# A change to a kernel

A Trainium2 kernel in Tile for eight cores. Each change is traced through the code before it is run; then its result is given, and at the end why.

## The inputs

From the reference program:

~~~python
kernel_name = 'mk_decoder_postln_d1_seqx_r8_d3d1ed'
~~~

The reference program's inputs, by name, type and shape, before any split over the cores:

~~~text
x: bfloat16 [64, 64, 256]
ctx_2048: bfloat16 [64, 64, 256]
L0_attn_qkv_w: bfloat16 [768, 256]
L0_attn_qkv_b: bfloat16 [768]
L0_attn_out_w: bfloat16 [256, 256]
L0_attn_out_b: bfloat16 [256]
L0_attn_alibi_slopes: bfloat16 [16]
L0_xattn_Wh: bfloat16 [2, 128, 128]
L0_xattn_wg_w: bfloat16 [256, 256]
L0_xattn_wo_w: bfloat16 [256, 256]
L0_xattn_gn_gamma: bfloat16 [256]
L0_xattn_gn_beta: bfloat16 [256]
L0_ffn_gate_w: bfloat16 [64, 256]
L0_ffn_experts_w1: bfloat16 [64, 176, 256]
L0_ffn_experts_w2: bfloat16 [64, 256, 176]
L0_ffn_shared_gate_up: bfloat16 [704, 256]
L0_ffn_shared_down: bfloat16 [256, 352]
~~~

## The kernel

This version passes the check below. Parts that the changes do not touch are left out, as marked.

~~~python
import contextlib
import math
import ml_dtypes
import numpy as np
import concourse.bass as bass
import concourse.tile as tile
from concourse import mybir
from concourse.libnrt import ArmIdentity, get_dma_mask_from_physical
AXES = ("core_a", "core_b", "hbm")
BF = mybir.dt.bfloat16
F32 = mybir.dt.float32
ALU = mybir.AluOpType
ACT = mybir.ActivationFunctionType
AX = mybir.AxisListType
NEG = -1.0e9
def input_shard_spec():
    return {
        "x": (AXES, None, None),
        "ctx_2048": (AXES, None, None),
        "L0_ffn_experts_w1": (AXES, None, None),
        "L0_ffn_experts_w2": (AXES, None, None),
    }
def _tables():
# ... lines 24 to 33 left out
    on = np.zeros((128, 2, 32))
# ... lines 35 to 55 left out
    par = (p // 16) % 2
# ... lines 57 to 60 left out
    D = np.where(expo[None] <= 0, gam[:, None, None] ** expo[None], 0.0)
    D = D / np.sqrt(D.sum(-1))[:, None, :] / math.sqrt(128.0)
# ... lines 63 to 70 left out
        res.append((np.concatenate(parts, axis=1).astype(dt), offs))
    return res
def kernel(tc, ins, outs):
    nc = tc.nc
    out = outs[0]
    GROUPS = [list(range(8))]
    tabs = _tables()
    dram = [nc.inline_tensor(tb, name="tbl%d" % i) for i, (tb, _) in enumerate(tabs)]
    with contextlib.ExitStack() as outer:
# ... lines 80 to 82 left out
        ep = early.enter_context(tc.sbuf_pool(name="early", bufs=1))
        pp = early.enter_context(tc.psum_pool(name="ps", bufs=6))
        pwp = early.enter_context(tc.psum_pool(name="pw", bufs=1))
        def ps(dt=F32):
            return pp.tile([128, 512 if dt == F32 else 1024], dt, name="ps", tag="ps")
        def pw(dt=F32):
            return pwp.tile([128, 2, 512 if dt == F32 else 1024], dt, name="pw", tag="pw")
        nc.scalar.preload_act_table_set("natural_log_exp_and_others")
        wall = cp.tile([128, 8, 5888], BF, name="wall")
        sall = cp.tile([128, 8, 64], F32, name="sall")
        x_sb = ep.tile([128, 4, 256], BF, name="x_sb", tag="g7")
        nc.sync.dma_start(out=x_sb[:], in_=ins["x"][:, :, :].rearrange("b (s t) d -> (b s) t d", t=4))
        Ts = [(cp if i in (0, 2) else ep).tile([128, tb.shape[1]], BF if i < 3 else F32, name="T%d" % i) for i, (tb, _) in enumerate(tabs)]
        TO = {n: (i, a, b) for i, (_, o) in enumerate(tabs) for n, (a, b) in o.items()}
        def tb_(n):
            i, a, b = TO[n]
            return Ts[i][:, a:b]
        nc.scalar.dma_start(out=Ts[0][:], in_=dram[0][:, :])
        wqkv = ep.tile([128, 6, 256], BF, name="wqkv", tag="g12")
        nc.sync.dma_start(out=wqkv[:], in_=ins["L0_attn_qkv_w"][:, :].rearrange("(c p) h -> p c h", p=128))
        slop = ep.tile([128, 16], BF, name="slop")
        nc.scalar.dma_start(out=slop[:], in_=ins["L0_attn_alibi_slopes"][:].rearrange("(o n) -> o n", o=1).broadcast_to([128, 16]))
        rows = ep.tile([6, 128], BF, name="rows")
        nc.scalar.dma_start(out=rows[:], in_=ins["L0_attn_qkv_b"][:].rearrange("(m p) -> m p", p=128))
        nc.sync.dma_start(out=Ts[3][:], in_=dram[3][:, :])
        orow = ep.tile([1, 256], BF, name="orow")
        nc.sync.dma_start(out=orow[:], in_=ins["L0_attn_out_b"][:].rearrange("(o n) -> o n", o=1))
        w1a = ep.tile([128, 8, 256], BF, name="w1a", tag="g4")
        w1b = ep.tile([96, 4, 256], BF, name="w1b")
# ... lines 112 to 115 left out
        w2n = ep.tile([128, 2, 8, 176], BF, name="w2n", tag="g6")
# ... lines 117 to 119 left out
        outw = ep.tile([128, 2, 256], BF, name="outw")
        nc.sync.dma_start(out=outw[:], in_=ins["L0_attn_out_w"][:, :].rearrange("(c p) h -> p c h", p=128))
        ctx_sb = ep.tile([128, 4, 256], BF, name="ctx_sb")
        nc.sync.dma_start(out=ctx_sb[:], in_=ins["ctx_2048"][:, :, :].rearrange("(t b) s d -> (b s) t d", b=2))
        wh = ep.tile([128, 2, 128], BF, name="wh")
        nc.sync.dma_start(out=wh[:], in_=ins["L0_xattn_Wh"][:, :, :].rearrange("h d e -> d h e"))
        wg = ep.tile([128, 2, 256], BF, name="wg")
        nc.sync.dma_start(out=wg[:], in_=ins["L0_xattn_wg_w"][:, :].rearrange("(c p) h -> p c h", p=128))
        wo = ep.tile([128, 2, 256], BF, name="wo")
        nc.sync.dma_start(out=wo[:], in_=ins["L0_xattn_wo_w"][:, :].rearrange("(c p) h -> p c h", p=128))
        gnb = ep.tile([128, 2, 256], BF, name="gnb")
        nc.sync.dma_start(out=gnb[:, 0, :], in_=ins["L0_xattn_gn_gamma"][:].rearrange("(o n) -> o n", o=1).broadcast_to([128, 256]))
        nc.sync.dma_start(out=gnb[:, 1, :], in_=ins["L0_xattn_gn_beta"][:].rearrange("(o n) -> o n", o=1).broadcast_to([128, 256]))
        gate = ep.tile([64, 256], BF, name="gate")
        nc.sync.dma_start(out=gate[:], in_=ins["L0_ffn_gate_w"][:, :])
        sgu = ep.tile([128, 2, 3, 256], BF, name="sgu")
# ... lines 136 to 139 left out
        sdn = ep.tile([128, 2, 352], BF, name="sdn")
        nc.sync.dma_start(out=sdn[:], in_=ins["L0_ffn_shared_down"][:, :].rearrange("(c p) i -> p c i", p=128))
        nc.sync.dma_start(out=Ts[2][:], in_=dram[2][:, :])
        ident = tb_("ident")
        ones = cp.tile([1, 128], BF, name="ones")
        nc.vector.memset(ones[:], 1.0)
        onec = cp.tile([128, 1], BF, name="onec")
        nc.vector.memset(onec[:], 1.0)
        vP = ep.tile([128, 4, 8, 64], BF, name="vP", tag="g5")
        nc.gpsimd.memset(vP[:], 0.0)
        eps = cp.tile([128, 2], F32, name="eps")
        nc.gpsimd.memset(eps[:, 0:1], 1e-5)
        nc.gpsimd.memset(eps[:, 1:2], 1e-3)
        ev = [0]
        def evac(out_ap, in_ap, eng=None):
            ev[0] += 1
            e = eng or ("v" if ev[0] % 2 else "s")
            if e == "v":
                nc.vector.tensor_copy(out_ap, in_ap)
            else:
                nc.scalar.copy(out_ap, in_ap)
        def trans(dst, s):
            np_ = s.shape[0]
            nc.tensor.transpose(dst, s, ident[0:np_, 0:np_])
        order = contextlib.ExitStack()
        order.enter_context(tc.manual_schedule(engines={mybir.EngineType.PE}))
        warm = ep.tile([128, 512], BF, name="warm", tag="g2")
        nc.gpsimd.memset(warm[:], 0.0)
        wt = pw()
        for _ in range(7):
            nc.tensor.matmul(wt[:, 0], lhsT=warm[:, 0:128], rhs=warm[:], start=True, stop=True)
        xT = ep.tile([128, 2, 512], BF, name="xT", tag="g8")
        for c in range(2):
            t = ps(BF)
            for tt in range(4):
                trans(t[:, tt * 128:(tt + 1) * 128], x_sb[:, tt, c * 128:(c + 1) * 128])
            evac(xT[:, c].rearrange("p (n t) -> p t n", t=4), t[:, 0:512].rearrange("p (t n) -> p t n", t=4), "vs"[c])
        wqT = ep.tile([128, 2, 6, 128], BF, name="wqT", tag="g14")
        for mp in range(3):
            t = ps(BF)
            tv = t[:, 0:512].rearrange("p (c m n) -> p c m n", c=2, m=2)
            for m2 in range(2):
                for c in range(2):
                    trans(tv[:, c, m2], wqkv[:, mp * 2 + m2, c * 128:(c + 1) * 128])
            evac(wqT[:, :, mp * 2:mp * 2 + 2, :], tv, "vsv"[mp])
        t = ps(BF)
        trans(t[:, 0:6], rows[0:6, :])
        bcol = ep.tile([128, 6], F32, name="bcol")
        nc.vector.tensor_copy(bcol[:], t[:, 0:6])
        bvc = ep.tile([128, 2], BF, name="bvc")
        nc.vector.tensor_copy(bvc[:], t[:, 4:6])
        qbs = ep.tile([128, 2, 2], F32, name="qbs")
        nc.vector.tensor_tensor(qbs[:], bcol[:, 0:2].unsqueeze(2).to_broadcast([128, 2, 2]),
                                tb_("par").unsqueeze(1).to_broadcast([128, 2, 2]), ALU.mult)
        qE = ep.tile([128, 2, 8, 2, 64], BF, name="qE", tag="g3")
        kT = ep.tile([128, 2, 512], BF, name="kT", tag="g11")
        par = tb_("par")
        for which in range(2):
            for c in range(2):
                m = which * 2 + c
                t = ps()
                for hc in range(2):
                    nc.tensor.matmul(t[:], lhsT=wqT[:, hc, m, :], rhs=xT[:, hc, :], start=hc == 0, stop=hc == 1)
                tv = t[:].rearrange("p (b q) -> p b q", b=8)
                if which == 0:
                    nc.vector.tensor_scalar(qE[:, c, :, 0, :], tv, bcol[:, c:c + 1], par[:, 0:1], ALU.add, ALU.mult)
                    nc.scalar.activation(qE[:, c, :, 1, :], tv, ACT.Identity, bias=qbs[:, c, 1:2], scale=par[:, 1:2])
                elif c == 0:
                    nc.vector.tensor_scalar(kT[:, c, :], t[:], bcol[:, 2:3], None, ALU.add)
                else:
                    nc.scalar.activation(kT[:, c, :], t[:], ACT.Identity, bias=bcol[:, 3:4])
        wmine = cp.tile([128, 4, 1472], BF, name="wmine", tag="g0")
        nc.gpsimd.memset(wmine[:, :, 1216:1472], 0.0)
        def weights1(g, e_):
            m2 = slice(2 * g, 2 * g + 2)
            t = pw(BF)
            for hc in range(2):
                for a in range(4):
                    trans(t[:, hc, a * 128:(a + 1) * 128], w1a[:, 4 * g + a, hc * 128:(hc + 1) * 128])
                for m in range(2):
                    trans(t[:, hc, 512 + m * 96:608 + m * 96], w1b[:, 2 * g + m, hc * 128:(hc + 1) * 128])
            for hc in range(2):
                evac(wmine[:, m2, hc * 352:hc * 352 + 256], t[:, hc, 0:512].rearrange("p (m n) -> p m n", m=2), e_[hc])
                evac(wmine[:, m2, hc * 352 + 256:hc * 352 + 352], t[:, hc, 512:704].rearrange("p (m n) -> p m n", m=2), e_[hc])
        def weights2(g, e_):
            m2 = slice(2 * g, 2 * g + 2)
            t = pw(BF)
            for a in range(4):
                for c in range(2):
                    trans(t[:, 0, (a * 2 + c) * 128:(a * 2 + c + 1) * 128], w2n[:, c, 4 * g + a, 0:128])
            for m in range(2):
                for c in range(2):
                    for e2 in range(2):
                        nc.tensor.transpose(t[64 * e2:64 * e2 + 48, 1, m * 256 + c * 128:m * 256 + (c + 1) * 128], w2n[:, c, 4 * g + 2 * m + e2, 128:176],
                                            ident, tile_position=(0, 64 * e2))
            evac(wmine[:, m2, 704:1216], t[:, 0].rearrange("p (m n) -> p m n", m=2), e_[0])
            for e2 in range(2):
                P = slice(64 * e2, 64 * e2 + 48)
                evac(wmine[P, m2, 1216:1472], t[P, 1, 0:512].rearrange("p (m n) -> p m n", m=2), e_[1])
        biasS = ep.tile([128, 4, 2, 64], BF, name="biasS")
        biasT = ep.tile([128, 4, 2, 2, 64], BF, name="biasT")
        tmpS = ep.tile([128, 4, 2, 64], F32, name="tmpS", tag="g13")
        tmpT = ep.tile([128, 4, 2, 2, 64], F32, name="tmpT", tag="g1")
        slv = slop[:].rearrange("p (c j r) -> p j c r", c=2, j=4)
        with tc.high_priority():
            for pr in range(2):
                P = slice(64 * pr, 64 * pr + 64)
                nc.vector.tensor_tensor(tmpS[P], slv[P, :, :, pr].unsqueeze(3).to_broadcast([64, 4, 2, 64]),
                                        tb_("relS")[P].unsqueeze(1).unsqueeze(1).to_broadcast([64, 4, 2, 64]), ALU.mult)
            nc.vector.tensor_tensor(biasS[:], tmpS[:], tb_("negS").unsqueeze(1).unsqueeze(1).to_broadcast([128, 4, 2, 64]), ALU.add)
# ... lines 250 to 254 left out
        mneg = ep.tile([128, 4, 2, 8], BF, name="mneg")
        def scores(bh):
            tv = []
            for jj in range(4):
                tv.append(ps()[:].rearrange("p (c b k) -> p c b k", c=2, b=4))
                nc.tensor.matmul(tv[jj], lhsT=ident, rhs=biasS[:, jj, :, :].unsqueeze(2).to_broadcast([128, 2, 4, 64]), start=True, stop=False, skip_group_check=True)
            for c in range(2):
                for b4 in range(4):
                    b = bh * 4 + b4
                    for jj in range(4):
                        rp = slice(32 * jj, 32 * jj + 32)
                        nc.tensor.matmul(tv[jj][:, c, b4, :], lhsT=qE[rp, c, b].rearrange("p r q -> p (r q)"), rhs=kT[rp, c, b * 64:(b + 1) * 64],
                                         start=False, stop=True, skip_group_check=True, tile_position=(32 * jj, 0))
            for jj in range(4):
                nc.vector.tensor_reduce(mneg[:, jj, :, bh * 4:(bh + 1) * 4], tv[jj], axis=AX.X, op=ALU.max, negate=True)
        PT = ep.tile([128, 4, 2, 2, 2, 2, 64], BF, name="PT", tag="g2")
        selm = tb_("selm").rearrange("p (j f n) -> p j f n", j=4, f=2)
        def scores_t(hf):
            tt_ = []
            for jj in range(4):
                tt_.append(ps())
                nc.tensor.matmul(tt_[jj][:].rearrange("p (c b n) -> p c b n", c=2, b=2), lhsT=ident,
                                 rhs=biasT[:, jj, :, :, :].rearrange("p c r q -> p c (r q)").unsqueeze(2).to_broadcast([128, 2, 2, 128]),
                                 start=True, stop=False, skip_group_check=True)
            for c in range(2):
                for b2 in range(2):
                    for bp in range(2):
                        b = hf * 4 + b2 * 2 + bp
                        for jj in range(4):
                            rp = slice(32 * jj, 32 * jj + 32)
                            o = tt_[jj][64 * bp:64 * bp + 64, (c * 2 + b2) * 128:(c * 2 + b2 + 1) * 128]
                            nc.tensor.matmul(o, lhsT=kT[rp, c, b * 64:(b + 1) * 64], rhs=qE[rp, c, b].rearrange("p r q -> p (r q)"),
                                             start=False, stop=False, skip_group_check=True, tile_position=(32 * jj, 64 * bp))
            return tt_
        def soft(hf, tt_):
            for jj in range(4):
                nc.tensor.matmul(tt_[jj][:], lhsT=selm[0:64, jj, hf, :], rhs=Rm[:].rearrange("p f n -> p (f n)"), start=False, stop=True, skip_group_check=True)
                nc.scalar.activation(PT[:, jj, hf].rearrange("p c b r q -> p (c b r q)"), tt_[jj][:], ACT.Exp)
        weights1(0, "ss")
        scores(0)
        weights2(0, "ss")
        scores(1)
        y = cp.tile([128, 4, 256], BF, name="y")
        cctx = tc.collective(replica_groups=GROUPS, shared_outs=[wall[:], sall[:]], sems=3)
        cc = cctx.__enter__()
        cc.remote_dma_broadcast_einops(wall[:, :, 0:2944], wmine[:, 0:2, :].rearrange("p m n -> p (m n)"), remote_sem=cc.sems[0], repeat="R p f -> S p R f")
        cc.wait_inc(cc.sems[0], 16, acquire=[wall[:, :, 0:2944]])
        wqv = wqT[:].rearrange("p c m n -> p c (m n)")
        t = pw()
        for tt in range(4):
            for hc in range(2):
                nc.tensor.matmul(t[:, tt // 2, (tt % 2) * 256:(tt % 2 + 1) * 256], lhsT=xT[:, hc, tt * 128:(tt + 1) * 128], rhs=wqv[:, hc, 512:768],
                                 start=tt % 2 == 0 and hc == 0, stop=hc == 1, skip_group_check=True)
        tv = t[:].rearrange("p a (b j r d) -> p a b j r d", b=2, r=2, d=16)
        vv = vP[:].rearrange("p (a b) j (r e d) -> p a b j r e d", a=2, r=2, e=2)
        for r_ in range(2):
            for a_ in range(2):
                nc.scalar.copy(vv[:, a_, :, :, r_, r_, :], tv[:, a_, :, :, r_, :])
        owT = ep.tile([128, 2, 256], BF, name="owT")
        t = ps(BF)
        for c in range(2):
            for m in range(2):
                trans(t[:, (c * 2 + m) * 128:(c * 2 + m + 1) * 128], outw[:, m, c * 128:(c + 1) * 128])
        evac(owT[:].rearrange("p c n -> p (c n)"), t[:, 0:512], "v")
        t = ps()
        for c in range(2):
            nc.tensor.matmul(t[0:1, 0:256], lhsT=bvc[:, c:c + 1], rhs=owT[:, c, :], start=c == 0, stop=False, skip_group_check=True)
        nc.tensor.matmul(t[0:1, 0:256], lhsT=ones[:, 0:1], rhs=orow[:], start=False, stop=True, skip_group_check=True)
        brow = ep.tile([1, 256], BF, name="brow")
        nc.vector.tensor_copy(brow[:], t[0:1, 0:256])
        st0 = scores_t(0)
        mt = ps(BF)
        nc.tensor.transpose(mt[0:64, 0:128], mneg[:].rearrange("p j c b -> p (j c b)"), ident)
        Rm = ep.tile([64, 4, 128], BF, name="Rm")
        nc.vector.tensor_tensor(Rm[:], mt[0:64, 0:128].unsqueeze(1).to_broadcast([64, 4, 128]),
                                tb_("maskR")[0:64].unsqueeze(2).to_broadcast([64, 4, 128]), ALU.mult)
        soft(0, st0)
        st1 = scores_t(1)
        soft(1, st1)
        cT = ep.tile([128, 2, 512], BF, name="cT", tag="g12")
        t = pw(BF)
        for c in range(2):
            for tt in range(4):
                trans(t[:, c, tt * 128:(tt + 1) * 128], ctx_sb[:, tt, c * 128:(c + 1) * 128])
        for h in range(2):
            trans(t[:, h, 512:640], wh[:, h, :])
        evac(cT[:], t[:, :, 0:512], "v")
        whT = ep.tile([128, 2, 128], BF, name="whT")
        evac(whT[:], t[:, :, 512:640], "v")
        oT = ep.tile([128, 2, 8, 64], BF, name="oT", tag="g10")
        onesP = tb_("onesP").rearrange("p (r n) -> p r n", r=2)
        def pv_half(hf):
            db = [ps(), ps()]
            ob = [ps(), ps()]
            for par_ in range(2):
                for jj in range(4):
                    for bp in range(2):
                        P = slice(64 * bp, 64 * bp + 64)
                        nc.tensor.matmul(db[bp][32 * jj:32 * jj + 32, 0:256].rearrange("p (f q) -> p f q", f=4),
                                         lhsT=onesP[P, par_, :],
                                         rhs=PT[P, jj, hf, :, :, par_, :].rearrange("p c b q -> p (c b) q"),
                                         start=par_ == 0, stop=False, skip_group_check=True, tile_position=(64 * bp, 32 * jj))
            for c in range(2):
                for b2 in range(2):
                    for par_ in range(2):
                        for jj in range(4):
                            for bp in range(2):
                                P = slice(64 * bp, 64 * bp + 64)
                                nc.tensor.matmul(ob[bp][32 * jj:32 * jj + 32, (c * 2 + b2) * 64:(c * 2 + b2 + 1) * 64],
                                                 lhsT=vP[P, hf * 2 + b2, c * 4 + jj, par_ * 32:par_ * 32 + 32],
                                                 rhs=PT[P, jj, hf, c, b2, par_, :],
                                                 start=c == 0 and b2 == 0 and par_ == 0, stop=False, skip_group_check=True, tile_position=(64 * bp, 32 * jj))
            for bp in range(2):
                rc = wp.tile([128, 256], F32, name="rc")
                nc.scalar.activation(rc[:], db[bp][:, 0:256], ACT.Ln)
                nc.scalar.activation(rc[:], rc[:], ACT.Exp, scale=-1.0)
                nc.vector.tensor_tensor(oT[:, :, bass.ds(hf * 4 + bp, 2, 2), :], ob[bp][:, 0:256].rearrange("p (c b q) -> p c b q", c=2, b=2),
                                        rc[:].rearrange("p (c b q) -> p c b q", c=2, b=2), ALU.mult)
        pv_half(0)
        K1 = ep.tile([128, 2, 512], BF, name="K1", tag="g14")
        t = pw()
        for h in range(2):
            nc.tensor.matmul(t[:, h], lhsT=wh[:, h, :], rhs=cT[:, h], start=True, stop=True)
        evac(K1[:], t[:], "v")
        zb = [ps(), ps()]
        zs = []
        for t in range(4):
            o = zb[t // 2][:, (t % 2) * 256:(t % 2 + 1) * 256]
            nc.tensor.matmul(o, lhsT=ident, rhs=x_sb[:, t, :], start=t % 2 == 0, stop=False, skip_group_check=True)
            nc.tensor.matmul(o, lhsT=ones[:], rhs=brow[:], start=False, stop=False, skip_group_check=True)
            zs.append(o)
        pv_half(1)
        K2 = ep.tile([128, 2, 512], BF, name="K2", tag="g3")
        t = pw()
        for h in range(2):
            nc.tensor.matmul(t[:, h], lhsT=whT[:, h, :], rhs=K1[:, h], start=True, stop=True)
        evac(K2[:], t[:], "v")
        V = ep.tile([128, 2, 512], BF, name="V", tag="g13")
        t = pw()
        for b in range(8):
            for h in range(2):
                nc.tensor.matmul(t[64 * h:64 * h + 64, b // 4, (b % 4) * 128:(b % 4 + 1) * 128], lhsT=cT[:, h, b * 64:(b + 1) * 64], rhs=wh[:, h, :],
                                 start=b % 4 == 0, stop=True, skip_group_check=True, tile_position=(0, 64 * h))
        evac(V[:], t[:], "v")
        oTf = oT[:].rearrange("p c b q -> p c (b q)")
        def stats(pieces, e, nm):
            res = []
            for g in range(0, 4, 2):
                mv = wp.tile([128, 2, 2], F32, name="mv" + nm)
                for i in range(2):
                    n = len(pieces[g + i])
                    st = wp.tile([128, n, 6], F32, name="st%d" % n)
                    for k_, p_ in enumerate(pieces[g + i]):
                        nc.vector.bn_stats(st[:, k_, :], p_)
                    nc.vector.bn_aggr(mv[:, i, :], st[:].rearrange("p n s -> p (n s)"))
                r = wp.tile([128, 2], F32, name="rstd" + nm)
                nc.scalar.activation(r[:], mv[:, :, 1], ACT.Ln, bias=eps[:, e:e + 1])
                nc.scalar.activation(r[:], r[:], ACT.Exp, scale=-0.5)
                res.append((mv, r))
            return res
        def negmr(mv, r, nm):
            m = wp.tile([128, 2], F32, name="nmr" + nm)
            nc.vector.scalar_tensor_tensor(m[:], mv[:, :, 0], -1.0, r[:], ALU.mult, ALU.mult)
            return m
        def layernorm(zs, o16, nm):
            for g, (mv, r) in enumerate(stats([[z] for z in zs], 0, nm)):
                m = negmr(mv, r, nm)
                nc.vector.tensor_scalar(o16[:, 2 * g, :], zs[2 * g], mv[:, 0, 0:1], r[:, 0:1], ALU.subtract, ALU.mult)
                nc.scalar.activation(o16[:, 2 * g + 1, :], zs[2 * g + 1], ACT.Identity, bias=m[:, 1:2], scale=r[:, 1:2])
        for t in range(4):
            for c in range(2):
                nc.tensor.matmul(zs[t], lhsT=oTf[:, c, t::4], rhs=owT[:, c], start=False, stop=c == 1, skip_group_check=True)
        x1b = ep.tile([128, 4, 256], BF, name="x1b")
        layernorm(zs, x1b, "1")
        x1T = ep.tile([128, 2, 4, 2, 64], BF, name="x1T", tag="g9")
        for c in range(2):
            t = ps(BF)
            for tt in range(4):
                trans(t[:, tt * 128:(tt + 1) * 128], x1b[:, tt, c * 128:(c + 1) * 128])
            tv = t[:, 0:512].rearrange("p (t h b s) -> p t h b s", t=4, h=2, b=4)
            for bh in range(2):
                evac(x1T[:, c, :, bh, :].rearrange("p b (s t) -> p t b s", t=4), tv[:, :, bh], "vs"[bh])
        smine = ep.tile([128, 64], F32, name="smine")
        sp = ps()
        for b in range(8):
            for h in range(2):
                nc.tensor.matmul(sp[64 * h:64 * h + 64, 0:64], lhsT=K2[:, h, b * 64:(b + 1) * 64], rhs=x1T[:, h, b % 4, b // 4, :],
                                 start=b == 0, stop=b == 7, skip_group_check=True, tile_position=(0, 64 * h))
        nc.vector.tensor_tensor(smine[:], sp[:, 0:64], tb_("dnT"), ALU.mult)
        cc.remote_dma_broadcast_einops(sall[:], smine[:], remote_sem=cc.sems[2], repeat="R p f -> S p R f")
        cc.wait_inc(cc.sems[2], 16, acquire=[sall[:]], block_collective=True)
        weights1(1, "sv")
        Wga = ep.tile([128, 4, 256], BF, name="Wga", tag="g12")
        Wgm = ep.tile([128, 4, 256], BF, name="Wgm", tag="g3")
        Wbt = ep.tile([128, 4, 256], BF, name="Wbt", tag="g4")
        for half in range(2):
            t = ps()
            for t2 in range(2):
                tt = half * 2 + t2
                for c in range(2):
                    nc.tensor.matmul(t[:, t2 * 256:(t2 + 1) * 256], lhsT=x1T[:, c, tt].rearrange("p h s -> p (h s)"), rhs=wg[:, c, :], start=t2 == 0 and c == 0, stop=c == 1, skip_group_check=True)
            nc.scalar.activation(Wga[:, half * 2:half * 2 + 2].rearrange("p t n -> p (t n)"), t[:], ACT.Relu)
        nc.vector.tensor_tensor(Wgm[:], Wga[:], gnb[:, 0, :].unsqueeze(1).to_broadcast([128, 4, 256]), ALU.mult)
        nc.vector.tensor_tensor(Wbt[:], Wga[:], gnb[:, 1, :].unsqueeze(1).to_broadcast([128, 4, 256]), ALU.mult)
        weights2(1, "sv")
        WbT = ep.tile([128, 2, 2, 4, 64], BF, name="WbT")
        for c in range(2):
            t = ps(BF)
            for tt in range(4):
                trans(t[:, tt * 128:(tt + 1) * 128], Wbt[:, tt, c * 128:(c + 1) * 128])
            evac(WbT[:, c].rearrange("p h b s -> p b h s"), t[:, 0:512].rearrange("p (b h s) -> p b h s", b=4, h=2), "vs"[c])
        WbTf = WbT[:].rearrange("p c h b s -> p c (h b s)")
        cc.remote_dma_broadcast_einops(wall[:, :, 2944:5888], wmine[:, 2:4, :].rearrange("p m n -> p (m n)"), remote_sem=cc.sems[1], repeat="R p f -> S p R f")
        cc.wait_inc(cc.sems[1], 16, acquire=[wall[:, :, 2944:5888]])
        cctx.__exit__(None, None, None)
        zb = [ps(), ps()]
        zs = []
        for t in range(4):
            o = zb[t // 2][:, (t % 2) * 256:(t % 2 + 1) * 256]
            nc.tensor.matmul(o, lhsT=ident, rhs=x1b[:, t, :], start=t % 2 == 0, stop=False, skip_group_check=True)
            for c in range(2):
                nc.tensor.matmul(o, lhsT=WbTf[:, c, t::4], rhs=wo[:, c, :], start=False, stop=False, skip_group_check=True)
            zs.append(o)
        gT = cp.tile([128, 2, 64], BF, name="gT")
        sguT = cp.tile([128, 2, 2, 352], BF, name="sguT")
        t = pw(BF)
        for hc in range(2):
            tv = t[:, hc, 0:704].rearrange("p (g i) -> p g i", g=2)
            for g in range(2):
                for k in range(3):
                    n = 128 if k < 2 else 96
                    trans(tv[:, g, k * 128:k * 128 + n], sgu[0:n, g, k, hc * 128:(hc + 1) * 128])
            trans(t[:, hc, 704:768], gate[:, hc * 128:(hc + 1) * 128])
        evac(sguT[:].rearrange("p h g i -> p h (g i)"), t[:, :, 0:704])
        evac(gT[:].rearrange("p c (m r e) -> p c m r e", m=4, r=8), t[:, :, 704:768].rearrange("p c (r m e) -> p c m r e", r=8, m=4))
        sdT = cp.tile([128, 3, 256], BF, name="sdT")
        t = pw(BF)
        tv = t[:, 0, 0:768].rearrange("p (k h) -> p k h", k=3)
        for k in range(3):
            n = 128 if k < 2 else 96
            for c in range(2):
                trans(tv[0:n, k, c * 128:(c + 1) * 128], sdn[:, c, k * 128:k * 128 + n])
        evac(sdT[:, 0:2], tv[:, 0:2])
        evac(sdT[0:96, 2], tv[0:96, 2])
        ssum = ep.tile([128, 64], F32, name="ssum")
        nc.vector.tensor_reduce(ssum[:], sall[:].rearrange("p r f -> p f r"), axis=AX.X, op=ALU.add)
        AT = ep.tile([128, 64], BF, name="AT")
        sneg = ep.tile([128, 64], F32, name="sneg")
        nc.vector.tensor_scalar(sneg[:], ssum[:], -1.0, 1.0, ALU.mult, ALU.max)
        nc.vector.tensor_tensor(AT[:], ssum[:], sneg[:], ALU.max)
        ob = pw()
        for bh in range(2):
            for h in range(2):
                P = slice(64 * h, 64 * h + 64)
                nc.tensor.matmul(ob[64 * bh:64 * bh + 64, h, :], lhsT=AT[P, :], rhs=V[P, bh, :], start=True, stop=True, skip_group_check=True, tile_position=(64 * h, 64 * bh))
        u = ep.tile([128, 4, 256], BF, name="u", tag="g1")
        G = ep.tile([128, 4, 256], BF, name="G", tag="g7")
        uv = u[:].rearrange("p t (h e) -> p t h e", h=2)
        for g, (mv, r) in enumerate(stats([[ob[:, h, t * 128:(t + 1) * 128] for h in range(2)] for t in range(4)], 1, "g")):
            m = negmr(mv, r, "g")
            for i in range(2):
                t = 2 * g + i
                nc.scalar.activation(uv[:, t], ob[:, :, t * 128:(t + 1) * 128], ACT.Identity, bias=m[:, i:i + 1], scale=r[:, i:i + 1])
            nc.vector.tensor_tensor(G[:, 2 * g:2 * g + 2], u[:, 2 * g:2 * g + 2], Wgm[:, 2 * g:2 * g + 2], ALU.mult)
        GT = ep.tile([128, 2, 2, 4, 64], BF, name="GT", tag="g8")
        for g in range(0, 4, 2):
            t = ps(BF)
            for c in range(2):
                for i in range(2):
                    trans(t[:, (c * 2 + i) * 128:(c * 2 + i + 1) * 128], G[:, g + i, c * 128:(c + 1) * 128])
            for c in range(2):
                evac(GT[:, c, :, g:g + 2, :].rearrange("p h b s -> p b h s"),
                     t[:, c * 256:(c + 1) * 256].rearrange("p (b h s) -> p b h s", b=2, h=2), "vs"[c])
        GTf = GT[:].rearrange("p c h b s -> p c (h b s)")
        for t in range(4):
            for c in range(2):
                nc.tensor.matmul(zs[t], lhsT=GTf[:, c, t::4], rhs=wo[:, c, :], start=False, stop=c == 1, skip_group_check=True)
        x2b = cp.tile([128, 4, 256], BF, name="x2b")
        layernorm(zs, x2b, "2")
        x2T = cp.tile([128, 2, 4, 128], BF, name="x2T")
        for g in range(0, 4, 2):
            t = ps(BF)
            for c in range(2):
                for i in range(2):
                    trans(t[:, (c * 2 + i) * 128:(c * 2 + i + 1) * 128], x2b[:, g + i, c * 128:(c + 1) * 128])
            evac(x2T[:, :, g:g + 2, :], t[:, 0:512].rearrange("p (c i n) -> p c i n", c=2, i=2), "v")
        x2Tf = x2T[:].rearrange("p c t n -> p c (t n)")
        order.close()
        comb = cp.tile([128, 4, 64], BF, name="comb")
        lt = ps()
        lg = lt[:, 0:256].rearrange("p (t e) -> p t e", t=4)
        for t in range(4):
            for c in range(2):
                nc.tensor.matmul(lg[:, t], lhsT=x2T[:, c, t, :], rhs=gT[:, c, :], start=t == 0 and c == 0, stop=c == 1, skip_group_check=True)
        m8 = ep.tile([128, 4, 8], F32, name="m8")
        for t in range(4):
            nc.vector.max(m8[:, t, :], lg[:, t])
        ee = ep.tile([128, 4, 64], F32, name="ee")
        nc.vector.tensor_tensor(ee[:], lg, m8[:, :, 0:1].to_broadcast([128, 4, 64]), ALU.subtract)
        nc.scalar.activation(ee[:], ee[:], ACT.Exp)
        mk = cp.tile([128, 4, 64], BF, name="mk")
        nc.vector.tensor_tensor(mk[:], lg, m8[:, :, 5:6].to_broadcast([128, 4, 64]), ALU.is_ge)
        nc.vector.tensor_tensor(ee[:], ee[:], mk[:], ALU.mult)
        sm = ep.tile([128, 4], F32, name="sm")
        nc.vector.tensor_reduce(sm[:], ee[:], axis=AX.X, op=ALU.add)
# ... lines 560 to 563 left out
        rk = cp.tile([128, 4, 64], BF, name="rk")
# ... lines 565 to 571 left out
        def rot(dt=F32):
            return pr.tile([128, 512 if dt == F32 else 1024], dt, name="rot", tag="rot")
        acc = [pa.tile([128, 512], F32, name="acc%d" % t)[:, 0:256] for t in range(4)]
        iota = tb_("iota").rearrange("p (s e) -> p s e", s=32)
        w1v = wall[:].rearrange("p r (m n) -> p r m n", m=4)
        def build_sel(q, rk_):
            E = slice(16 * q, 16 * q + 16)
            sel = fp.tile([128, 4, 32, 16], BF, name="sel", bufs=3)
            nc.vector.tensor_tensor(sel[:], iota.unsqueeze(1).to_broadcast([128, 4, 32, 16]),
                                    rk_[:, :, E].unsqueeze(2).to_broadcast([128, 4, 32, 16]), ALU.is_equal)
            sw = fp.tile([128, 4, 32, 16], BF, name="sw", bufs=3)
            (nc.vector if q == 0 else nc.gpsimd).tensor_tensor(sw[:], sel[:], comb[:, :, E].unsqueeze(2).to_broadcast([128, 4, 32, 16]), ALU.mult)
            return sel, sw
        def gather(g, sel):
            e0 = g % 2 * 8
            xg = fp.tile([128, 2, 8, 128], BF, name="xg")
            for hc in range(2):
                for th in range(2):
                    t = rot()
                    for i in range(2):
                        nc.tensor.matmul(t[:, i * 256:(i + 1) * 256], lhsT=x2b[:, 2 * th + i, hc * 128:(hc + 1) * 128], rhs=sel[:, 2 * th + i, :, e0:e0 + 8],
                                         start=i == 0, stop=True, skip_group_check=True)
                    evac(xg[:, hc, :, th * 64:th * 64 + 64].rearrange("p e (t s) -> p e t s", t=2),
                         t[:].rearrange("p (t s e) -> p e t s", t=2, s=32), "vs"[hc])
            return xg
        def sel_t(g, sw):
            e0 = g % 2 * 8
            st = fp.tile([128, 8, 128], BF, name="selT")
            t = rot(BF)
            for e in range(8):
                for tt in range(4):
                    nc.tensor.transpose(t[32 * tt:32 * tt + 32, e * 128:(e + 1) * 128], sw[:, tt, :, e0 + e], ident, tile_position=(0, 32 * tt))
            evac(st[:].rearrange("p e n -> p (e n)"), t[:], "v")
            return st
        def w_of(g, e):
            return w1v[:, 4 * (g % 2) + e // 2, g // 2, :]
        def up(g, xg):
            hA = fp.tile([128, 8, 128], BF, name="hA")
            hB = fp.tile([128, 4, 128], BF, name="hB")
# ... lines 611 to 628 left out
        def down(g, hs):
            hA, hB = hs
            ys = fp.tile([128, 8, 256], BF, name="ys")
            for half in range(2):
# ... lines 633 to 638 left out
                for i in range(2):
                    for e2 in range(2):
                        P = slice(64 * e2, 64 * e2 + 48)
# ... lines 642 to 647 left out
        def combine(st, ys, last=False):
            for e in range(8):
                for t in range(4):
                    P = slice(32 * t, 32 * t + 32)
                    nc.tensor.matmul(acc[t], lhsT=st[P, e, :], rhs=ys[P, e, :], start=False, stop=last and e == 7, skip_group_check=True, tile_position=(32 * t, 0))
        def routed(gs, rk_):
            sels = {}
            def sel_of(g):
                if g // 2 not in sels:
                    sels[g // 2] = build_sel(g // 2, rk_)
                return sels[g // 2]
# ... lines 659 to 680 left out
        for k in range(3):
# ... lines 682 to 686 left out
            sg = fp.tile([128, 512], BF, name="sg")
            nc.scalar.activation(sg[0:n], pg[0:n, :], ACT.Silu)
            hs_ = fp.tile([128, 512], BF, name="hs")
# ... lines 690 to 693 left out
        cmax = cp.tile([1, 4], F32, name="cmax")
        nc.vector.tensor_reduce(cmax[:], ct[0:1, 0:256].rearrange("p (t q e) -> p q t e", t=4, q=4), axis=AX.XY, op=ALU.max)
        c1 = cp.tile([1, 1], F32, name="c1")
        nc.vector.tensor_reduce(c1[:], cmax[:], axis=AX.X, op=ALU.max)
        ci = cp.tile([1, 5], mybir.dt.int32, name="ci")
# ... lines 699 to 701 left out
        with tc.If(call > 32, preferred_fallthrough_block=False):
            rkx = [cp.tile([128, 4, 64], BF, name="rkx%d" % r) for r in range(3)]
# ... lines 704 to 714 left out
        mhalf = cp.tile([128, 1], F32, name="mhalf")
        nc.gpsimd.memset(mhalf[:], -0.5)
        yall = cp.tile([128, 8, 1024], BF, name="yall", tag="g0")
        nc.gpsimd.memset(yall[:], 0.0)
        ov = out[:, :, :].rearrange("(r b) (s t) d -> (b s) r t d", r=8, t=4)
        with tc.collective(replica_groups=GROUPS, shared_outs=[yall[:]], sems=4) as cc:
            mvs, rs3 = [], []
            for t in range(4):
                mv = wp.tile([128, 2], F32, name="mv3", bufs=4)
                r = wp.tile([128, 1], F32, name="rstd3", bufs=4)
                st = wp.tile([128, 6], F32, name="st3", bufs=4)
# ... lines 726 to 729 left out
                if t % 2:
                    m = wp.tile([128, 1], F32, name="nmr3")
# ... lines 732 to 735 left out
            for t in range(4):
                H = slice(256 * t, 256 * t + 256)
                for arm in tc.SwitchCoreId([mybir.EngineType.Pool], n=128):
# ... lines 739 to 743 left out
                    if rank == 0:
                        total = sum(bin(get_dma_mask_from_physical(c.pa.phys, dst.phys)).count("1") for c in chip)
                        cc.wait_inc(cc.sems[t], total, acquire=[yall[:, :, H]])
                nc.sync.dma_start(out=ov[:, :, t, :], in_=yall[:, :, H])
~~~

## The check

Each version is built for the chip and then run in the instruction-level simulator with its race detector on. The run must end, and the outputs must be finite and agree with the reference within bounds. A version can fail by a data race, a semaphore race, a deadlock, NaN or inf, wrong values, a read of memory that it has not written, or a refusal by the build. The simulator fills memory that was never written with NaN and refuses most reads of bytes that still belong to an earlier tile. Tile gives a tile its slot at its first write; tiles of one tag take their slots in the order in which the code first writes them, while other ready work may be reordered; a deadlock over slots is found when the kernel is built.

## Change 1, to the kernel above

~~~diff
--- before.py
+++ after.py
@@ -164,9 +164,9 @@
         order = contextlib.ExitStack()
         order.enter_context(tc.manual_schedule(engines={mybir.EngineType.PE}))
         warm = ep.tile([128, 512], BF, name="warm", tag="g2")
-        nc.gpsimd.memset(warm[:], 0.0)
+        nc.vector.memset(warm[:], 0.0)
         wt = pw()
-        for _ in range(7):
+        for _ in range(6):
             nc.tensor.matmul(wt[:, 0], lhsT=warm[:, 0:128], rhs=warm[:], start=True, stop=True)
         xT = ep.tile([128, 2, 512], BF, name="xT", tag="g8")
         for c in range(2):
@@ -201,11 +201,15 @@
                 for hc in range(2):
                     nc.tensor.matmul(t[:], lhsT=wqT[:, hc, m, :], rhs=xT[:, hc, :], start=hc == 0, stop=hc == 1)
                 tv = t[:].rearrange("p (b q) -> p b q", b=8)
-                if which == 0:
-                    nc.vector.tensor_scalar(qE[:, c, :, 0, :], tv, bcol[:, c:c + 1], par[:, 0:1], ALU.add, ALU.mult)
-                    nc.scalar.activation(qE[:, c, :, 1, :], tv, ACT.Identity, bias=qbs[:, c, 1:2], scale=par[:, 1:2])
-                elif c == 0:
-                    nc.vector.tensor_scalar(kT[:, c, :], t[:], bcol[:, 2:3], None, ALU.add)
+                if c == 0:
+                    if which == 0:
+                        for r_ in range(2):
+                            nc.vector.tensor_scalar(qE[:, c, :, r_, :], tv, bcol[:, c:c + 1], par[:, r_:r_ + 1], ALU.add, ALU.mult)
+                    else:
+                        nc.vector.tensor_scalar(kT[:, c, :], t[:], bcol[:, 2:3], None, ALU.add)
+                elif which == 0:
+                    for r_ in range(2):
+                        nc.scalar.activation(qE[:, c, :, r_, :], tv, ACT.Identity, bias=qbs[:, c, r_:r_ + 1], scale=par[:, r_:r_ + 1])
                 else:
                     nc.scalar.activation(kT[:, c, :], t[:], ACT.Identity, bias=bcol[:, 3:4])
         wmine = cp.tile([128, 4, 1472], BF, name="wmine", tag="g0")
@@ -299,6 +303,7 @@
         cc = cctx.__enter__()
         cc.remote_dma_broadcast_einops(wall[:, :, 0:2944], wmine[:, 0:2, :].rearrange("p m n -> p (m n)"), remote_sem=cc.sems[0], repeat="R p f -> S p R f")
         cc.wait_inc(cc.sems[0], 16, acquire=[wall[:, :, 0:2944]])
+        st0 = scores_t(0)
         wqv = wqT[:].rearrange("p c m n -> p c (m n)")
         t = pw()
         for tt in range(4):
@@ -310,6 +315,12 @@
         for r_ in range(2):
             for a_ in range(2):
                 nc.scalar.copy(vv[:, a_, :, :, r_, r_, :], tv[:, a_, :, :, r_, :])
+        mt = ps(BF)
+        nc.tensor.transpose(mt[0:64, 0:128], mneg[:].rearrange("p j c b -> p (j c b)"), ident)
+        Rm = ep.tile([64, 4, 128], BF, name="Rm")
+        nc.vector.tensor_tensor(Rm[:], mt[0:64, 0:128].unsqueeze(1).to_broadcast([64, 4, 128]),
+                                tb_("maskR")[0:64].unsqueeze(2).to_broadcast([64, 4, 128]), ALU.mult)
+        soft(0, st0)
         owT = ep.tile([128, 2, 256], BF, name="owT")
         t = ps(BF)
         for c in range(2):
@@ -322,14 +333,11 @@
         nc.tensor.matmul(t[0:1, 0:256], lhsT=ones[:, 0:1], rhs=orow[:], start=False, stop=True, skip_group_check=True)
         brow = ep.tile([1, 256], BF, name="brow")
         nc.vector.tensor_copy(brow[:], t[0:1, 0:256])
-        st0 = scores_t(0)
-        mt = ps(BF)
-        nc.tensor.transpose(mt[0:64, 0:128], mneg[:].rearrange("p j c b -> p (j c b)"), ident)
-        Rm = ep.tile([64, 4, 128], BF, name="Rm")
-        nc.vector.tensor_tensor(Rm[:], mt[0:64, 0:128].unsqueeze(1).to_broadcast([64, 4, 128]),
-                                tb_("maskR")[0:64].unsqueeze(2).to_broadcast([64, 4, 128]), ALU.mult)
-        soft(0, st0)
+        nc.tensor.matmul(t[:, 256:512], lhsT=ones[:], rhs=brow[:], start=False, stop=True, skip_group_check=True)
+        xb = ep.tile([128, 4, 256], BF, name="xb")
+        nc.vector.tensor_tensor(xb[:], x_sb[:], t[:, 256:512].unsqueeze(1).to_broadcast([128, 4, 256]), ALU.add)
         st1 = scores_t(1)
+        weights1(1, "vv")
         soft(1, st1)
         cT = ep.tile([128, 2, 512], BF, name="cT", tag="g12")
         t = pw(BF)
@@ -371,31 +379,21 @@
                 nc.vector.tensor_tensor(oT[:, :, bass.ds(hf * 4 + bp, 2, 2), :], ob[bp][:, 0:256].rearrange("p (c b q) -> p c b q", c=2, b=2),
                                         rc[:].rearrange("p (c b q) -> p c b q", c=2, b=2), ALU.mult)
         pv_half(0)
+        zb = [ps(), ps()]
+        zs = [zb[t // 2][:, (t % 2) * 256:(t % 2 + 1) * 256] for t in range(4)]
+        for g in range(2):
+            nc.tensor.matmul(zb[g][:], lhsT=ident, rhs=xb[:, 2 * g:2 * g + 2, :].rearrange("p t d -> p (t d)"), start=True, stop=False, skip_group_check=True)
         K1 = ep.tile([128, 2, 512], BF, name="K1", tag="g14")
         t = pw()
         for h in range(2):
             nc.tensor.matmul(t[:, h], lhsT=wh[:, h, :], rhs=cT[:, h], start=True, stop=True)
         evac(K1[:], t[:], "v")
-        zb = [ps(), ps()]
-        zs = []
-        for t in range(4):
-            o = zb[t // 2][:, (t % 2) * 256:(t % 2 + 1) * 256]
-            nc.tensor.matmul(o, lhsT=ident, rhs=x_sb[:, t, :], start=t % 2 == 0, stop=False, skip_group_check=True)
-            nc.tensor.matmul(o, lhsT=ones[:], rhs=brow[:], start=False, stop=False, skip_group_check=True)
-            zs.append(o)
         pv_half(1)
         K2 = ep.tile([128, 2, 512], BF, name="K2", tag="g3")
         t = pw()
         for h in range(2):
             nc.tensor.matmul(t[:, h], lhsT=whT[:, h, :], rhs=K1[:, h], start=True, stop=True)
-        evac(K2[:], t[:], "v")
-        V = ep.tile([128, 2, 512], BF, name="V", tag="g13")
-        t = pw()
-        for b in range(8):
-            for h in range(2):
-                nc.tensor.matmul(t[64 * h:64 * h + 64, b // 4, (b % 4) * 128:(b % 4 + 1) * 128], lhsT=cT[:, h, b * 64:(b + 1) * 64], rhs=wh[:, h, :],
-                                 start=b % 4 == 0, stop=True, skip_group_check=True, tile_position=(0, 64 * h))
-        evac(V[:], t[:], "v")
+        evac(K2[:], t[:], "s")
         oTf = oT[:].rearrange("p c b q -> p c (b q)")
         def stats(pieces, e, nm):
             res = []
@@ -424,6 +422,14 @@
         for t in range(4):
             for c in range(2):
                 nc.tensor.matmul(zs[t], lhsT=oTf[:, c, t::4], rhs=owT[:, c], start=False, stop=c == 1, skip_group_check=True)
+        V = ep.tile([128, 2, 512], BF, name="V", tag="g13")
+        t = pw()
+        for b in range(8):
+            for h in range(2):
+                nc.tensor.matmul(t[64 * h:64 * h + 64, b // 4, (b % 4) * 128:(b % 4 + 1) * 128], lhsT=cT[:, h, b * 64:(b + 1) * 64], rhs=wh[:, h, :],
+                                 start=b % 4 == 0, stop=True, skip_group_check=True, tile_position=(0, 64 * h))
+        evac(V[:], t[:], "s")
+        weights2(1, "sv")
         x1b = ep.tile([128, 4, 256], BF, name="x1b")
         layernorm(zs, x1b, "1")
         x1T = ep.tile([128, 2, 4, 2, 64], BF, name="x1T", tag="g9")
@@ -443,7 +449,6 @@
         nc.vector.tensor_tensor(smine[:], sp[:, 0:64], tb_("dnT"), ALU.mult)
         cc.remote_dma_broadcast_einops(sall[:], smine[:], remote_sem=cc.sems[2], repeat="R p f -> S p R f")
         cc.wait_inc(cc.sems[2], 16, acquire=[sall[:]], block_collective=True)
-        weights1(1, "sv")
         Wga = ep.tile([128, 4, 256], BF, name="Wga", tag="g12")
         Wgm = ep.tile([128, 4, 256], BF, name="Wgm", tag="g3")
         Wbt = ep.tile([128, 4, 256], BF, name="Wbt", tag="g4")
@@ -456,7 +461,20 @@
             nc.scalar.activation(Wga[:, half * 2:half * 2 + 2].rearrange("p t n -> p (t n)"), t[:], ACT.Relu)
         nc.vector.tensor_tensor(Wgm[:], Wga[:], gnb[:, 0, :].unsqueeze(1).to_broadcast([128, 4, 256]), ALU.mult)
         nc.vector.tensor_tensor(Wbt[:], Wga[:], gnb[:, 1, :].unsqueeze(1).to_broadcast([128, 4, 256]), ALU.mult)
-        weights2(1, "sv")
+        cc.remote_dma_broadcast_einops(wall[:, :, 2944:5888], wmine[:, 2:4, :].rearrange("p m n -> p (m n)"), remote_sem=cc.sems[1], repeat="R p f -> S p R f")
+        cc.wait_inc(cc.sems[1], 16, acquire=[wall[:, :, 2944:5888]])
+        cctx.__exit__(None, None, None)
+        ssum = ep.tile([128, 64], F32, name="ssum")
+        nc.vector.tensor_reduce(ssum[:], sall[:].rearrange("p r f -> p f r"), axis=AX.X, op=ALU.add)
+        AT = ep.tile([128, 64], BF, name="AT")
+        sneg = ep.tile([128, 64], F32, name="sneg")
+        nc.vector.tensor_scalar(sneg[:], ssum[:], -1.0, 1.0, ALU.mult, ALU.max)
+        nc.vector.tensor_tensor(AT[:], ssum[:], sneg[:], ALU.max)
+        ob = pw()
+        for bh in range(2):
+            for h in range(2):
+                P = slice(64 * h, 64 * h + 64)
+                nc.tensor.matmul(ob[64 * bh:64 * bh + 64, h, :], lhsT=AT[P, :], rhs=V[P, bh, :], start=True, stop=True, skip_group_check=True, tile_position=(64 * h, 64 * bh))
         WbT = ep.tile([128, 2, 2, 4, 64], BF, name="WbT")
         for c in range(2):
             t = ps(BF)
@@ -464,9 +482,6 @@
                 trans(t[:, tt * 128:(tt + 1) * 128], Wbt[:, tt, c * 128:(c + 1) * 128])
             evac(WbT[:, c].rearrange("p h b s -> p b h s"), t[:, 0:512].rearrange("p (b h s) -> p b h s", b=4, h=2), "vs"[c])
         WbTf = WbT[:].rearrange("p c h b s -> p c (h b s)")
-        cc.remote_dma_broadcast_einops(wall[:, :, 2944:5888], wmine[:, 2:4, :].rearrange("p m n -> p (m n)"), remote_sem=cc.sems[1], repeat="R p f -> S p R f")
-        cc.wait_inc(cc.sems[1], 16, acquire=[wall[:, :, 2944:5888]])
-        cctx.__exit__(None, None, None)
         zb = [ps(), ps()]
         zs = []
         for t in range(4):
@@ -475,6 +490,15 @@
             for c in range(2):
                 nc.tensor.matmul(o, lhsT=WbTf[:, c, t::4], rhs=wo[:, c, :], start=False, stop=False, skip_group_check=True)
             zs.append(o)
+        u = ep.tile([128, 4, 256], BF, name="u", tag="g1")
+        G = ep.tile([128, 4, 256], BF, name="G", tag="g7")
+        uv = u[:].rearrange("p t (h e) -> p t h e", h=2)
+        for g, (mv, r) in enumerate(stats([[ob[:, h, t * 128:(t + 1) * 128] for h in range(2)] for t in range(4)], 1, "g")):
+            m = negmr(mv, r, "g")
+            for i in range(2):
+                t = 2 * g + i
+                nc.scalar.activation(uv[:, t], ob[:, :, t * 128:(t + 1) * 128], ACT.Identity, bias=m[:, i:i + 1], scale=r[:, i:i + 1])
+            nc.vector.tensor_tensor(G[:, 2 * g:2 * g + 2], u[:, 2 * g:2 * g + 2], Wgm[:, 2 * g:2 * g + 2], ALU.mult)
         gT = cp.tile([128, 2, 64], BF, name="gT")
         sguT = cp.tile([128, 2, 2, 352], BF, name="sguT")
         t = pw(BF)
@@ -496,26 +520,6 @@
                 trans(tv[0:n, k, c * 128:(c + 1) * 128], sdn[:, c, k * 128:k * 128 + n])
         evac(sdT[:, 0:2], tv[:, 0:2])
         evac(sdT[0:96, 2], tv[0:96, 2])
-        ssum = ep.tile([128, 64], F32, name="ssum")
-        nc.vector.tensor_reduce(ssum[:], sall[:].rearrange("p r f -> p f r"), axis=AX.X, op=ALU.add)
-        AT = ep.tile([128, 64], BF, name="AT")
-        sneg = ep.tile([128, 64], F32, name="sneg")
-        nc.vector.tensor_scalar(sneg[:], ssum[:], -1.0, 1.0, ALU.mult, ALU.max)
-        nc.vector.tensor_tensor(AT[:], ssum[:], sneg[:], ALU.max)
-        ob = pw()
-        for bh in range(2):
-            for h in range(2):
-                P = slice(64 * h, 64 * h + 64)
-                nc.tensor.matmul(ob[64 * bh:64 * bh + 64, h, :], lhsT=AT[P, :], rhs=V[P, bh, :], start=True, stop=True, skip_group_check=True, tile_position=(64 * h, 64 * bh))
-        u = ep.tile([128, 4, 256], BF, name="u", tag="g1")
-        G = ep.tile([128, 4, 256], BF, name="G", tag="g7")
-        uv = u[:].rearrange("p t (h e) -> p t h e", h=2)
-        for g, (mv, r) in enumerate(stats([[ob[:, h, t * 128:(t + 1) * 128] for h in range(2)] for t in range(4)], 1, "g")):
-            m = negmr(mv, r, "g")
-            for i in range(2):
-                t = 2 * g + i
-                nc.scalar.activation(uv[:, t], ob[:, :, t * 128:(t + 1) * 128], ACT.Identity, bias=m[:, i:i + 1], scale=r[:, i:i + 1])
-            nc.vector.tensor_tensor(G[:, 2 * g:2 * g + 2], u[:, 2 * g:2 * g + 2], Wgm[:, 2 * g:2 * g + 2], ALU.mult)
         GT = ep.tile([128, 2, 2, 4, 64], BF, name="GT", tag="g8")
         for g in range(0, 4, 2):
             t = ps(BF)
~~~

### Trace

1. Diff in order.
   - `warm` memset moves to the vector engine, with 6 warm matmuls (`wt`, pw).
   - `qE`/`kT` evacuation: c=0 goes wholly to vector, c=1 wholly to scalar, using `qbs[:, c, r_]` and `par[:, r_]`.
   - `scores_t(0)` moves before the value projection. `mt`, `Rm` and `soft(0)` move before `owT` (tag ps).
   - The `brow` bank `t` gains a matmul into columns 256:512, and a new tile `xb` takes x plus that result.
   - `weights1(1)` moves between `scores_t(1)` and `soft(1)` (pw).
   - `zb` is seeded from `xb`, with one 512-wide matmul per bank, before K1.
   - K2 is evacuated by scalar. `V` (g13, pw) moves behind the adds into `zs`, and `weights2(1)` moves before `layernorm`.
   - The second broadcast and the collective exit move earlier. The `ssum`/`AT`/`ob` block moves before `WbT`, and the `u`/`G` block before `gT`.

2. Warm. The vector engine may write a BF SBUF tile. All matmuls into `wt` carry `start=True`, and nothing reads the values, so the count has no effect. Closed.

3. Q/K evacuation. For c=0, r_=0 and 1, vector computes (t+bcol)·par[r_] into `qE[:, 0, :, r_, :]`. For c=1, scalar computes par[r_]·t + qbs[1, r_], and `qbs` is written as bcol·par for both r. Both are the same product, and all four (c, r_) blocks are written. `par` comes from table 3, which is F32, and is legal as a scale. Closed.

4. Do the moved scores starve the six ps slots, given that PE runs in program order? `scores_t(0)` holds 4. The value projection uses pw. `mt` is the fifth and needs only `mneg`, written by `scores(0)` and `scores(1)` earlier. `Rm` is written before `soft(0)` reads it. `soft(0)` then frees the four through Exp. No later PE instruction is needed to free them. Closed.

5. The `brow` bank. The printed lines are:
   - `matmul(t[0:1, 0:256], lhsT=bvc[:, c:c + 1], ... start=c == 0 ...)`
   - `matmul(t[0:1, 0:256], lhsT=ones[:, 0:1], rhs=orow[:], start=False ...)`
   - the copy to `brow`
   - the new `matmul(t[:, 256:512], lhsT=ones[:], rhs=brow[:], start=False, stop=True ...)`

   Shapes: [1,128] against [1,256] gives [128,256] fp32, 1 KiB inside one 2 KiB bank. The operands are legal. Tile orders the copy against the later write of the bank.

   What do the written-bits hold there? The only `start=True` in this tile has M=1. The Trainium skill's PSUM page says that such a matmul clears bits over the whole bank, but only in the 32-partition quadrants it writes. So partitions 0–31, columns 256–511, are clear and get overwritten. Partitions 32–127 are not cleared by anything in this tile.

6. What does the bank's last user leave in partitions 32–127? Counting ps tiles in printed order:
   - xT 0–1, wqT 2–4, rows 5, Q/K 6–9
   - scores(0) 10–13, scores(1) 14–17, st0 18–21
   - mt 22, owT 23, the `brow` tile 24

   With six slots reused in turn, tile 24 takes the slot of tile 18, which is `st0[0]`. That tile was written over all 128 partitions and 512 columns, first by `lhsT=ident ... start=True` and then by `soft`'s closing matmul over `tt_[jj][:]`. Its bits are therefore set on every quadrant and column. The new matmul, without start, adds 1·brow to `st0[0]`'s score residue on partitions 32–127.

   (Lines 250–254 are left out. They stand among the bias tables, and the count assumes that they take no ps tile.)

7. Could another slot save it?
   - If tile 24 took `owT`'s bank: that bank was written by BF transposes over 128 partitions. By the same page these clear the bank's bits and, for 2-byte output, were not seen to set them. The add would then be an overwrite.
   - If it took `mt`'s bank: that transpose covers partitions 0–63 only, so quadrants 2–3 keep bits from an older user, a full-width score tile under the same rotation.

   So one choice among the plausible ones is benign. Slot order beyond first-write order is not settled by the printed lines, but turn-taking gives `st0[0]`.

8. Where does the residue go? `xb` reads `t[:, 256:512]` on all 128 partitions, then seeds `zb`, then layernorm, then the output. Residue from scores would not be small. The accumulating write itself consumes the bytes of a tile already released, before any output exists. The earlier code avoided this by adding `brow` inside the `zb` banks, where a full-height `start=True` had just run.

9. `xb` and seeding. `xb` has one PSUM input and one SBUF input on vector, which is legal. It is written before the `zb` matmul reads it. That matmul covers 128×512 with `start=True`, so the later `start=False` adds land on set bits. Two zb tiles plus the four in `pv_half(1)` make six. Closed.

10. `weights1(1)` between `scores_t(1)` and `soft(1)`: it takes only pw, and its evacuations wait on nothing from `soft(1)`. It reads `w1a` (g4) before `Wbt` (g4) is written. It writes `wmine[:, 2:4]`, while broadcast 0 reads only `wmine[:, 0:2]`. Closed.

11. `V` on g13 follows `tmpS`, whose reads end at `biasS`. It still reads `cT` (g12) before `Wga` takes that slot. K2 takes g3 after `qE`'s last use in `scores_t(1)`, and `Wgm` follows K2's use in `sp`. `weights2(1)` comes before its broadcast. The semaphores are still used in the order 0, 2, 1, each with a wait of 16 and its acquire. Closed.

12. `ob` holds pw from the moved block until `u` is made. The next pw user is the `gT` tile, after `u`/`G` in program order. `stats` and `u` need no later PE work. `sall` is read after its wait and after the exit, as before. `G` (g7) follows `x_sb`, whose last reader is now `xb`. Closed.

13. Weighing. One fault stands: the `start=False` matmul onto `t[:, 256:512]`, in three quadrants that no start of this tile has cleared. Under turn-taking it accumulates onto `st0[0]`'s bytes. If the checker counts an accumulate as a read, it refuses there, before any comparison; otherwise the result is finite and wrong. The first is met earlier. The forecast is a stale read of another tile's PSUM data, with wrong values as the near alternative and a pass only if the slot happens to be `owT`'s.

Verdict before the run: it reads memory that it has not written, or goes out of bounds (chance of passing: 17 in 100).

### Result

The version read memory that it had not written, or went out of bounds.

~~~text
concourse.bass_interp.WorkerFailure: Worker process crashed during simulation: 1 (exit code 1), 2 (exit code 1), 3 (exit code 1), 4 (exit code 1), 5 (exit code 1), 6 (exit code 1), 7 (exit code 1), 8 (exit code 1)
Worker 1 raised RuntimeError: Attempt to read data for psum tensor ps_458 (id: 29) accessed memory that's potentially conflicting with
- ps_340 (line 87, id: 20)
(The other workers' errors are in this exception's `raised`, and on stderr.)
~~~

## Trying a fix

Steps 5 and 6 found this: the accumulate of `brow` into `t[:, 256:512]` adds where older written-bits survive; by the message it counts as a read there. `ps_458` fits the `brow` tile and `ps_340` its slot's earlier user; line 87 is only the shared `ps()` allocator. The matmul needs its own full-height start.

~~~diff
--- before.py
+++ after.py
@@ -334,5 +334,5 @@
         brow = ep.tile([1, 256], BF, name="brow")
         nc.vector.tensor_copy(brow[:], t[0:1, 0:256])
-        nc.tensor.matmul(t[:, 256:512], lhsT=ones[:], rhs=brow[:], start=False, stop=True, skip_group_check=True)
+        nc.tensor.matmul(t[:, 256:512], lhsT=ones[:], rhs=brow[:], start=True, stop=True, skip_group_check=True)
         xb = ep.tile([128, 4, 256], BF, name="xb")
         nc.vector.tensor_tensor(xb[:], x_sb[:], t[:, 256:512].unsqueeze(1).to_broadcast([128, 4, 256]), ALU.add)
~~~

With M=128 the start clears the bits in all four quadrants and overwrites 128x256 values, so nothing old is added. Columns 0:256 lose bits, not data, and their group is closed and already copied to `brow`. No slot or byte total changes. The remaining risk is a second fault in the moved blocks, or the extra bfloat16 rounding in `xb`; the trace closes the former and the latter is small. A pass is expected. Chance of passing: 87 in 100.

The patched version passed the check.

The passing run confirms that the full-height start removes the refused read. Neither the row sum nor the rounding in `xb` was tested apart from the rest of the change, and the patched version was not run on a chip. The patch cures the fault: the bits of all four quadrants are cleared before the write. It gives up no overlap and no part of the change.

## Why change 1 failed

The deciding rule is from the Trainium skill's PSUM page: `first_mm` clears bits over the bank only in the 32-partition quadrants that its matmul writes, so a matmul without start can count on clear bits only in quadrants that an earlier start, or a transpose with 1- or 2-byte output, has covered. Before the change, a full-height `start=True` over `x_sb` in each `zb` bank protected the adds of `brow`.

A chip would be harmed given those set bits: the page says such a matmul adds silently, so `xb` would carry score residue on the partitions where they are set (not run).

The trace in hindsight. Steps 5 and 6 decided it. Step 6's count of tiles holds: the `brow` tile is 24 of `ps`, and with the `pw` tiles it is the 29th PSUM tile from `wt` as 1, which is the message's id. This rests on the left-out lines among the bias tables taking no PSUM tile, as step 6 said.

Step 13 left open whether an accumulate counts as a read; the message settles that it does, ahead of any comparison. Step 7's escape through `owT`'s bank did not occur, since a conflict was reported.

Step 6 is false in the slot that it picks: `st0[0]` would be id 22, while id 20 is the third tile of `scores(1)`, so the slots were not reused strictly in turn. The same wrong tile stands in steps 7 and 13. The case that fits the ids is the second of step 7, `mt`'s bank with an older score tile beneath; that `mt` stood in between is inferred. In that case `mt`'s transpose has cleared quadrants 0 and 1, so only partitions 64–127 keep set bits, and step 6's partitions 32–127 are too wide as well. The fault itself is the one that the trace named.

To carry over. When a `start=False` matmul is added into a PSUM tile, check that the tile's earlier starts in the same bank covered every 32-partition quadrant that the new output writes.
